# A change to a kernel

A Trainium2 kernel in raw Bass. Each change is traced through the code before it is run; then its result is given, and at the end why.

## The inputs

From the reference program:

~~~python
kernel_name = 'mk_perceiver_d2_seqx_r4_42bd12'
~~~

The reference program's inputs, by name, type and shape:

~~~text
x: float32 [1, 128, 256]
ctx_1024: float32 [1, 12544, 256]
mask_SxS_bc0: bool [128, 128]
L0_xattn_Wq: float32 [256, 256]
L0_xattn_Wk: float32 [256, 256]
L0_xattn_Wv: float32 [256, 256]
L0_xattn_hist_W: float32 [256, 512]
L0_xattn_hist_b: float32 [512]
L0_xattn_hist_ln_g: float32 [512]
L0_xattn_hist_ln_b: float32 [512]
L0_xattn_ctx_W1: float32 [512, 128]
L0_xattn_ctx_b1: float32 [128]
L0_xattn_ctx_W2: float32 [128, 1]
L0_xattn_ctx_b2: float32 [1]
L0_xattn_kg_W1: float32 [512, 256]
L0_xattn_kg_b1: float32 [256]
L0_xattn_kg_ln_g: float32 [256]
L0_xattn_kg_ln_b: float32 [256]
L0_xattn_kg_W2: float32 [256, 144]
L0_xattn_kg_b2: float32 [144]
L0_xattn_proj_W: float32 [256, 256]
L0_xattn_proj_b: float32 [256]
L0_attn_Wh: float32 [256, 256]
L0_attn_bh: float32 [256]
L0_attn_Wq: float32 [256, 256]
L0_attn_bq: float32 [256]
L0_attn_Wk: float32 [256, 256]
L0_attn_bk: float32 [256]
L0_attn_Wv: float32 [256, 256]
L0_attn_bv: float32 [256]
L0_attn_beta: float32 [256]
L0_attn_ln_w: float32 [256]
L0_attn_ln_b: float32 [256]
L0_attn_Wo: float32 [256, 256]
L0_attn_bo: float32 [256]
L0_ffn_Wg: float32 [16, 256]
L0_ffn_We_gate: float32 [16, 128, 256]
L0_ffn_We_up: float32 [16, 128, 256]
L0_ffn_We_down: float32 [16, 256, 128]
L0_ffn_Ws_gate: float32 [512, 256]
L0_ffn_Ws_up: float32 [512, 256]
L0_ffn_Ws_down: float32 [256, 512]
L0_ffn_Wsg: float32 [1, 256]
L1_xattn_Wq: float32 [256, 256]
L1_xattn_bq: float32 [256]
L1_xattn_Wo: float32 [256, 256]
L1_xattn_bo: float32 [256]
L1_attn_w_qkvff: float32 [1280, 256]
L1_attn_w_gated: float32 [256, 256]
L1_attn_b_gated: float32 [256]
L1_attn_w_proj: float32 [256, 256]
L1_attn_b_proj: float32 [256]
L1_attn_gn_w: float32 [256]
L1_attn_gn_b: float32 [256]
L1_attn_w_ff: float32 [256, 512]
L1_attn_rms_w: float32 [256]
L1_ffn_U1: float32 [256, 64]
L1_ffn_V1: float32 [64, 1024]
L1_ffn_b1: float32 [1024]
L1_ffn_U2: float32 [1024, 64]
L1_ffn_V2: float32 [64, 256]
L1_ffn_b2: float32 [256]
~~~

## The kernel

This version passes the check below. Parts that the changes do not touch are left out, as marked.

~~~python
from contextlib import ExitStack
import numpy as np
import concourse.bass as bass
from concourse import mybir
F32 = mybir.dt.float32
F32R = mybir.dt.float32r
U8 = mybir.dt.uint8
U32 = mybir.dt.uint32
ALU = mybir.AluOpType
ACT = mybir.ActivationFunctionType
AX_X = mybir.AxisListType.X
P = 128
# ... lines 13 to 15 left out
H = 16
HD = D // H
S = 12544
# ... lines 19 to 32 stand in the diff
NJ = S // SC
KT = SC // P
SW = SC // 2
# ... lines 36 to 48 left out
class Steps:
    def __init__(self, sem, names):
        self.sem, self.names, self.at = sem, names.split(), 0
    def done(self, ins, name):
        assert self.names[self.at] == name, (self.names[self.at], name)
        self.at += 1
        ins.then_inc(self.sem, 1)
    def wait(self, eng, name):
        eng.wait_ge(self.sem, self.names.index(name) + 1)
def wait_at(eng, sem, value):
    if isinstance(value, int) and value <= 0:
        return
    eng.wait_ge(sem, value)
# ... lines 62 to 64 left out
    before = n - 1
# ... lines 66 to 79 left out
def pack_columns(parts):
    at, out = 0, {}
    for name, width in parts:
# ... lines 83 to 105 left out
CONST_COLS, N_CONST = pack_columns([
    ("ident", P), ("same_head", P), ("shift_down", P), ("shift_up", P), ("sel_high", 4 * P), ("sel_low", 4 * P),
    ("iota", E), ("pair_rows", 2)])
HIST_COLS, N_HIST = pack_columns([
    ("W", KD * C2), ("W1", CT * P), ("W2", 1), ("b", CT), ("g", CT), ("beta", CT), ("b1", 1), ("b2", 1)])
L0_COLS, N_L0 = pack_columns([
    ("x_q", KD * D), ("x_k", KD * D), ("x_v", KD * D), ("x_proj", KD * D), ("kg1", CT * D), ("kg2", KD * H * 9),
    ("a_kvh", KD * 3 * D), ("a_q", KD * D), ("a_o", KD * D), ("gates", KD * (E + 1)), ("a_bq", KD),
    ("kg_g", D), ("kg_b", D), ("beta", D), ("ln_w", D), ("ln_b", D)])
L0_ROWS, N_ROWS0 = pack_columns([("kg_b1", D), ("kg_b2", H * 9), ("proj_b", D), ("a_kvh", 3 * D), ("a_bo", D)])
# ... lines 116 to 123 stand in the diff
    ("rms", D), ("gn_w", D), ("gn_b", D), ("u1", KD * 64), ("b1", FH // P), ("u2", FH // P * 64)])
L1_ROWS, N_ROWS1 = pack_columns([("b_gated", D), ("b_proj", D), ("b2", D)])
V_COLS, N_V = pack_columns([("v1", FH), ("v2", D)])
TABLE_COLS, N_TABLES = pack_columns([("cos", 2 * D), ("sin", 2 * D), ("decay", H * T)])
def constants():
    out = np.zeros((P, N_CONST), np.float32)
    def put(name, values):
        at, width = CONST_COLS[name]
        out[:, at:at + width] = values
# ... lines 133 to 149 left out
def tables():
    f = np.float32
    half = D // 2
    scale_vec = (np.arange(0, D, 2, dtype=f) + f(0.4 * D)) / f(1.4 * D)
    power = np.arange(-T // 2, T - T // 2, dtype=f) / f(128)
    scale = (scale_vec[None, :] ** power[:, None]).astype(f)
# ... lines 156 to 167 left out
def build_kernel(nc, ctx_t, x_in, mask_in, const_in, hist_in, l0_in, rows0_in, xw_in, x_bo_in, x_o_in, l1_in, rows1_in, v_in,
                 tables_in, out):
    with ExitStack() as outer:
        def sem(name):
            return outer.enter_context(nc.semaphore(name))
        def sb(name, shape, dt=F32, scope=outer):
            return scope.enter_context(nc.sbuf_tensor(name, shape, dt))
        bank = outer.enter_context(nc.psum_tensor("bank", [P, 8, 512], F32))
        const = sb("const", [P, N_CONST])
# ... lines 177 to 181 left out
        half_power = sb("half_power", [P, 2])
# ... lines 183 to 187 left out
        def part(tile, cols, name, k=None):
            at, width = cols[name]
            view = tile[:, at:at + width]
            return view if k is None else view.rearrange("p (k n) -> p k n", k=k)
        ident = part(const, CONST_COLS, "ident")
        same_head = part(const, CONST_COLS, "same_head")
# ... lines 194 to 203 stand in the diff
        w_high = sb("w_high", [P, KD, C2], F32R, scope=la)
        w_low = sb("w_low", [P, KD, C2], F32R, scope=la)
        w_mean = sb("w_mean", [P, KD], scope=la)
# ... lines 207 to 213 stand in the diff
        hc_low = sb("hc_low", [P, 2, KD, CH], F32R, scope=la)
# ... lines 215 to 231 stand in the diff
        keep = sb("keep", [P, T], scope=lb)
        hide = sb("hide", [P, T], scope=lb)
        q_blocks = sb("q_blocks", [P, KD, 8, T], scope=lb)
        kT = sb("kT", [P, KD, T], scope=lb)
        v0 = sb("v0", [P, D], scope=lb)
        att = sb("att", [P, 3, H, T + 2], scope=lb)
        conv = sb("conv", [P, H, T], scope=lb)
        tap_part = sb("tap_part", [P, H - DVE_HEADS, T], scope=lb)
        probT = sb("probT", [P, H, T], scope=lb)
# ... lines 241 to 247 stand in the diff
        kg_n = sb("kg_n", [P, D], scope=lb)
        kg_h = sb("kg_h", [P, D], scope=lb)
        kg_hT = sb("kg_hT", [P, KD, P], scope=lb)
        kern = sb("kern", [P, H, 9], scope=lb)
        kern_m = sb("kern_m", [P, H], scope=lb)
        s_max = sb("s_max", [P, H], scope=lb)
        s_sum = sb("s_sum", [P, H], scope=lb)
        o0 = sb("o0", [P, D], scope=lb)
        oT = sb("oT", [P, KD, T], scope=lb)
# ... lines 257 to 346 left out
        lf.close()
        v_hist = {name: part(hw, HIST_COLS, name) for name in HIST_COLS}
        w_raw = part(hw, HIST_COLS, "W", KD)
# ... lines 350 to 356 stand in the diff
        dve_s = Steps(sem("dve_steps"), DVE_STEPS)
        act_s = Steps(sem("act_steps"), ACT_STEPS)
# ... lines 359 to 369 stand in the diff
        c_max, c_red = sem("c_max"), sem("c_red")
        c_vt, c_val = sem("c_vt"), sem("c_val")
        c_new, c_nt, c_ntc = sem("c_new"), sem("c_nt"), sem("c_ntc")
        c_al, c_alx, c_rs, c_hm = sem("c_al"), sem("c_alx"), sem("c_rs"), sem("c_hm")
        c_a1 = sem("c_a1")
        c_q = [sem("c_q0"), sem("c_q1")]
        c_sc, c_exp = sem("c_sc"), sem("c_exp")
        c_wt, c_ev = sem("c_wt"), sem("c_ev")
        gates_passed = sem("gates_passed")
        c_ot, c_add = sem("c_ot"), sem("c_add")
        block = outer.enter_context(nc.Block())
        @block.sync
        def _(sp):
# ... lines 383 to 402 stand in the diff
            def load_ctx(j):
                wait_at(sp, c_high, j)
                wait_at(sp, c_low, j)
                sp.dma_start(s_raw[:, :, :], hist_src[:, :, bass.ds(j * SC, SC)]).then_inc(c_loaded, 16)
            for j in range(3):
                load_ctx(j)
            with sp.Fori(3, NJ) as j:
                load_ctx(j)
            sp.wait_ge(c_val, KT * NJ)
            sp.wait_ge(c_kl, 4 * NJ)
            for b in range(2):
                for q in range(4):
                    sp.wait_ge(c_stack[b][q], 48 * NJ // 2)
            sp.dma_start(w1[:, :], l1_in).then_inc(ld_l1, 16)
            sp.dma_start(rows1[:, :], rows1_in).then_inc(ld_l1, 16)
            sp.dma_start(v_w[:, :], v_in).then_inc(ld_l1, 16)
            sp.dma_start(x_o[:, :, :], x_o_in.rearrange("(k d) n -> d k n", d=HD)).then_inc(ld_xo, 16)
            sp.wait_ge(c_sc, PAIRS * (NJ - 1))
            sp.dma_start(tab[:, :], tables_in).then_inc(ld_l1, 16)
            dve_s.wait(sp, "x6")
            sp.dma_start(out, x[:, :]).then_inc(stored, 16)
            sp.wait_ge(stored, 16)
        @block.tensor
        def _(pe):
            def product(out_ap, pairs):
                for n, (lhs, rhs) in enumerate(pairs):
                    last = nc.tensor.matmul(out_ap, lhs, rhs, start=(n == 0), stop=(n == len(pairs) - 1))
                return last
            dve_s.wait(pe, "hist_constants")
# ... lines 432 to 440 stand in the diff
                    last = product(bank[:, 2 * b + half, (c % 2) * CH:(c % 2 + 1) * CH],
                                   [(w[:, k, cols], v[:, b, k]) for k in range(KD)
                                    for w, v in ((w_high, hc_high), (w_low, hc_high), (w_high, hc_low))])
                last.then_inc(h_proj, 1)
            def mean_square(n):
# ... lines 446 to 492 stand in the diff
                    last = nc.tensor.transpose(bank[:, at, k * P:(k + 1) * P], src[:, k * P:(k + 1) * P], ident)
                pe_s.done(last, name_out)
            def bias(rows, cols, name, lo=0, width=None):
                at, n = cols[name]
                width = n if width is None else width
                return (ones_row[0:1, :], rows[0:1, at + lo:at + lo + width])
            pe.wait_ge(ld_small, 32)
            pe.wait_ge(ld_l0, 16 * L0_PIECES)
# ... lines 501 to 604 left out
            def contract(r):
# ... lines 606 to 610 left out
                        last = nc.tensor.matmul(bank[:, 6 + n // 2, (n % 2) * D:(n % 2 + 1) * D], hid[:, r % 2, n],
                                                down[:, r * ER + n], start=True, stop=True)
                else:
# ... lines 614 to 619 stand in the diff
                for u in range(2 * r - 2, 2 * r):
                    if r == 1:
                        dve_s.wait(pe, "g_neg")
# ... lines 623 to 625 left out
                    keys_product(u // 4, u // 4, u % 4, at=u % 2)
# ... lines 627 to 631 left out
            pe.wait_ge(ld_xw, 32)
# ... lines 633 to 653 left out
            def turn_maxima(j, b):
                pe.wait_ge(c_new, j + 1)
                nc.tensor.transpose(bank[0:H, 7, 0:T], neg_max[:, b, :].bitcast(F32), ident).then_inc(c_nt, 1)
            def turn_sums(j, half):
                pe.wait_ge(c_ev, NG * j + 4 * half + 4)
# ... lines 659 to 667 left out
            def sums_read(j, half):
                return lambda: pe.wait_ge(c_add, 2 * j + half + 1)
# ... lines 670 to 685 left out
            def weigh(j, b, p):
# ... lines 687 to 689 left out
                for u in (2 * p, 2 * p + 1):
# ... lines 691 to 693 left out
                    for hh in range(2):
                        at = 32 * (2 * hh + k % 2)
# ... lines 696 to 767 left out
            pe.wait_ge(ld_xo, 16)
# ... lines 769 to 824 left out
            pe_s.done(product(bank[:, 5, 0:D], [(qT2[:, :], v2w), bias(rows1, L1_ROWS, "b2")]), "out6")
        @block.scalar
        def _(act):
            own = [0]
            def link(ins):
                own[0] += 1
                ins.then_inc(act_own, 1)
                act.wait_ge(act_own, own[0])
# ... lines 833 to 887 stand in the diff
            own[0] += 1
            act_s.done(A(v0[:, :], bank[:, 3, 0:D], ACT.Copy), "kv0")
            for n, name in ((0, "shift_down"), (1, "shift_up")):
                for b in range(4):
                    pe_s.wait(act, f"{name}{b}")
                    act_s.done(A(att[:, 2 * n, 4 * b:4 * b + 4, 1:T + 1],
                                 bank[:, b, :].rearrange("p (h t) -> p h t", t=T), ACT.Copy),
                               ("down0_", "up0_")[n] + str(b))
            dve_s.wait(act, "g_shift")
# ... lines 897 to 902 left out
            for h in range(H):
                if h == DVE_HEADS:
                    dve_s.wait(act, "s_max_rest")
                ins = A(conv[:, h, :], conv[:, h, :], ACT.Exp, bias=s_max[:, h:h + 1], accum_out=s_sum[:, h:h + 1])
# ... lines 907 to 918 left out
            def keys_high(j, b, n, u, at=7):
# ... lines 920 to 924 left out
                A(k_high[:, b, m, w * SW:(w + 1) * SW], bank[:, at, 0:SW], ACT.Identity,
                  bias=xb[:, m:m + 1]).then_inc(c_kh, 1)
            for r in range(E // ER + 1):
# ... lines 928 to 932 left out
                if r == 1:
                    act.wait_ge(ld_xw, 32)
# ... lines 935 to 937 left out
            def value_copy(j, b, k):
# ... lines 939 to 943 left out
                A(v, bank[:, 7, 0:D].rearrange("p (h c) -> p h c", c=HD), ACT.Copy).then_inc(c_val, 1)
            def exponentials(j, b, p):
                act.wait_ge(c_sc, PAIRS * j + p + 1)
                wait_at(act, c_wt, PAIRS * j + p - NPB + 1)
                A(prob[:, p % NPB, :, :], bank[:, bank_of(EXP_BANKS, p), :].rearrange("p (u t) -> p u t", u=2),
                  ACT.Exp).then_inc(c_exp, 1)
            def sums_copy(j, g):
                act.wait_ge(c_wt, PAIRS * j + (KT * g + KT - 1) // 2 + 1)
                wait_at(act, c_ot, 2 * (j - 1) + g // 4 + 1)
                A(o_part[:, g, :], bank[:, 2 + g % 2, 0:T], ACT.Copy).then_inc(c_ev, 1)
            def rescale(j):
                act.wait_ge(c_al, j + 1)
                wait_at(act, c_rs, j)
                A(alpha[:, :], alpha_log[:, :], ACT.Exp).then_inc(c_alx, 1)
# ... lines 958 to 988 left out
            b1 = part(w1, L1_COLS, "b1")
            for c in range(FH // P):
                ins = A(hT[:, c, :], bank[:, 2 + c // 4, (c % 4) * T:(c % 4 + 1) * T], ACT.Gelu_apprx_tanh,
                        bias=b1[:, c:c + 1])
            act_s.done(ins, "hT")
        @block.gpsimd
        def _(pool):
            TT = nc.gpsimd.tensor_tensor
            nc.gpsimd.memset(half_power[:, 0:1], -0.5).then_inc(pool_own, 1)
            pool_s.done(nc.gpsimd.memset(half_power[:, 1:2], 0.5), "half_power")
            pool.wait_ge(pool_own, 1)
            pool_s.wait(pool, "half_power")
            pool.wait_ge(ld_const, 16)
            def low_part(n, b):
                pool.wait_ge(h_high, n + 1)
# ... lines 1004 to 1027 stand in the diff
                pool_s.done(TT(to, of, half_power[:, which:which + 1].broadcast_to([P, n]), ALU.pow), name_out)
            power("var1", "rstd1", rstd[:, :], var_eps[:, :])
            power("var_kg", "rstd_kg", rstd[:, :], var_eps[:, :])
# ... lines 1031 to 1033 left out
            def link(ins):
                passed[0] += 1
                ins.then_inc(pool_own, 1)
                pool.wait_ge(pool_own, passed[0])
# ... lines 1038 to 1049 left out
            def context_low(j):
                pool.wait_ge(c_high, j + 1)
                TT(s_low[:, :, :], s_raw[:, :, :], s_high[:, :, :].bitcast(F32), ALU.subtract).then_inc(c_low, 1)
            def gate(number):
                wait_at(pool, gates_passed, number)
                TT(gate_cell[:, :], half_power[0:1, 0:1], half_power[0:1, 0:1], ALU.mult).then_inc(gates_passed, 1)
# ... lines 1056 to 1101 left out
        def _(dve):
            V = nc.vector
            own = [0]
            def link(ins):
                own[0] += 1
                ins.then_inc(dve_own, 1)
                dve.wait_ge(dve_own, own[0])
            def done(ins, name):
                dve_s.done(ins, name)
# ... lines 1111 to 1117 stand in the diff
            link(V.tensor_reduce(w_mean[:, :], w_raw, AX_X, ALU.add))
            link(V.tensor_scalar(w_mean[:, :], w_mean[:, :], 1.0 / C2, None, ALU.mult))
            link(V.tensor_tensor(w_centered[:, :, :], w_raw, w_mean[:, :].unsqueeze(2).broadcast_to([P, KD, C2]),
                                 ALU.subtract))
            link(V.tensor_copy(w_high[:, :, :], w_centered[:, :, :]))
            link(V.tensor_tensor(w_low[:, :, :], w_centered[:, :, :], w_high[:, :, :].bitcast(F32), ALU.subtract))
            link(V.tensor_copy(w2_wide[:, :], v_hist["W2"].broadcast_to([P, P])))
# ... lines 1125 to 1207 stand in the diff
                src = x if src is None else src
                link(V.bn_stats(stats6[:, :], src))
                link(V.bn_aggr(mv[:, :], stats6[:, :]))
                done(V.tensor_scalar(var_eps[:, :], mv[:, 1:2], LN_EPS, None, ALU.add), f"var{n}")
                pool_s.wait(dve, f"rstd{n}")
            def norm_turn(n):
                layer_norm(n, x[:, :])
                done(V.tensor_scalar(xn[:, :], x[:, :], mv[:, 0:1], rstd[:, :], ALU.subtract, ALU.mult), f"xn{n}")
# ... lines 1216 to 1219 left out
            dve.wait_ge(ld_small, 32)
# ... lines 1221 to 1229 left out
            def head_blocks(out, b, m, name=None):
                ins = V.tensor_tensor(out[:, m], b.unsqueeze(1).broadcast_to([P, 8, T]),
                                      head_col.unsqueeze(2).broadcast_to([P, 8, T]), ALU.mult)
                link(ins) if name is None else done(ins, name)
            head_blocks(q_blocks, bank[:, 1, 0:T], 0)
            head_blocks(q_blocks, bank[:, 1, T:2 * T], 1, "q_blocks0")
            for b in range(4):
                pe_s.wait(dve, f"scores0_{b}")
                done(V.scalar_tensor_tensor(out=att[:, 1, 4 * b:4 * b + 4, 1:T + 1],
                                            in0=bank[:, 4 + b, :].rearrange("p (h t) -> p h t", t=T), scalar=HD ** -0.5,
# ... lines 1240 to 1254 stand in the diff
            layer_norm("_kg", bank[:, 4, 0:D])
            link(V.tensor_scalar(kg_n[:, :], bank[:, 4, 0:D], mv[:, 0:1], rstd[:, :], ALU.subtract, ALU.mult))
            link(V.tensor_tensor(kg_n[:, :], kg_n[:, :], part(w0, L0_COLS, "kg_g"), ALU.mult))
            done(V.tensor_tensor(kg_n[:, :], kg_n[:, :], part(w0, L0_COLS, "kg_b"), ALU.add), "kg_n")
# ... lines 1259 to 1262 left out
            link(V.tensor_reduce(kern_m[:, :], kp, AX_X, ALU.max))
# ... lines 1264 to 1271 left out
            for tap in range(9):
                for h in range(DVE_HEADS):
                    src = att[:, tap // 3, h, tap % 3:tap % 3 + T]
                    if tap == 0:
                        ins = V.tensor_scalar(conv[:, h, :], src, kern[:, h, 0:1], None, ALU.mult)
                    else:
                        dve.wait_ge(dve_own, own[0] - DVE_HEADS + 1)
                        ins = V.scalar_tensor_tensor(out=conv[:, h, :], in0=src, scalar=kern[:, h, tap:tap + 1],
                                                     in1=conv[:, h, :], op0=ALU.mult, op1=ALU.add)
                    ins.then_inc(dve_own, 1)
                    own[0] += 1
            dve.wait_ge(dve_own, own[0])
# ... lines 1284 to 1304 left out
            dve.wait_ge(ld_xw, 32)
# ... lines 1306 to 1314 left out
            def keys_low(j, b, u, at=7):
                m, w = divmod(u, 2)
                dve.wait_ge(c_kh, 4 * j + u + 1)
                V.scalar_tensor_tensor(out=k_low[:, b, m, w * SW:(w + 1) * SW], in0=bank[:, at, 0:SW],
                                       scalar=xb[:, m:m + 1], in1=k_high[:, b, m, w * SW:(w + 1) * SW].bitcast(F32),
                                       op0=ALU.add, op1=ALU.subtract).then_inc(c_kl, 1)
# ... lines 1321 to 1323 left out
            link(V.tensor_tensor(h_beta[:, :], bank[:, 3, 0:D], part(w0, L0_COLS, "beta"), ALU.add))
# ... lines 1325 to 1366 left out
            def mix(r):
                pe_s.wait(dve, f"contract{r}")
                last = r == E // ER
                for n in range(1 if last else ER):
                    w = s_gate[:, :] if last else score[:, r * ER + n:r * ER + n + 1]
                    ins = V.scalar_tensor_tensor(out=x[:, :], in0=bank[:, 6 + n // 2, (n % 2) * D:(n % 2 + 1) * D],
# ... lines 1373 to 1407 left out
            def reduce_unit(j, v):
# ... lines 1409 to 1412 left out
                V.tensor_reduce(unit_max[:, h, w:w + 1], bank[:, bank_of(MAX_BANKS, v), 0:SW], AX_X, ALU.max, negate=True).then_inc(c_red, 1)
            def new_maxima(j, b, n):
# ... lines 1415 to 1423 left out
                V.tensor_tensor(alpha_log[:, :], neg_max[:, b, :].bitcast(F32), neg_max[:, 1 - b, :].bitcast(F32),
                                ALU.subtract).then_inc(c_al, 1)
# ... lines 1426 to 1434 left out
            def add_sums(j, half):
                dve.wait_ge(c_ot, 2 * j + half + 1)
                dve.wait_ge(c_rs, j + 1)
                wait_at(dve, c_add, 2 * j + half)
                a = acc[:, 4 * half:4 * half + 4]
                parts = bank[:, 7, :].rearrange("p (g q c) -> p g q c", g=4, q=4)
                V.tensor_tensor(a, a, parts[:, :, 0:4:2, 0:VW], ALU.add).then_inc(c_a1, 1)
                dve.wait_ge(c_a1, 2 * j + half + 1)
                V.tensor_tensor(a, a, parts[:, :, 1:4:2, 0:VW], ALU.add).then_inc(c_add, 1)
# ... lines 1444 to 1540 left out
def kernel(**inputs):
# ... lines 1542 to 1552 left out
    X, A, F = "L0_xattn_", "L0_attn_", "L0_ffn_"
# ... lines 1554 to 1557 left out
    l0 = np.concatenate([
        tiles(a[X + "Wq"]), tiles(a[X + "Wk"]), tiles(a[X + "Wv"]), tiles(a[X + "proj_W"]), tiles(a[X + "kg_W1"]),
        tiles(a[X + "kg_W2"]), tiles(kvh), tiles(a[A + "Wq"][:, by_head]), tiles(a[A + "Wo"][by_head, :]),
        tiles(np.concatenate([a[F + "Wg"].T, a[F + "Wsg"].T], 1)), column(a[A + "bq"][by_head]),
        row(a[X + "kg_ln_g"]), row(a[X + "kg_ln_b"]), row(a[A + "beta"][by_head]), row(a[A + "ln_w"][by_head]),
        row(a[A + "ln_b"][by_head])], 1)
    rows0 = np.concatenate([a[X + "kg_b1"], a[X + "kg_b2"], a[X + "proj_b"]]
                           + [a[A + n][by_head] for n in ("bk", "bv", "bh")] + [a[A + "bo"]])[None]
    ffn = np.concatenate([
# ... lines 1567 to 1574 stand in the diff
    xw = np.concatenate([tiles(a[C + "Wq"].T[:, order]), column(a[C + "bq"][order])], 1)
    l1 = np.concatenate([
        tiles(qkvff[:, :3 * D]), tiles(qkvff[:, 3 * D:]), tiles(a[R + "w_gated"].T), tiles(a[R + "w_proj"].T),
        tiles(a[R + "w_ff"].T), row(a[R + "rms_w"]), row(a[R + "gn_w"]), row(a[R + "gn_b"]), tiles(a[L + "U1"]),
        column(a[L + "b1"]), tiles(a[L + "U2"])], 1)
    rows1 = np.concatenate([a[R + "b_gated"], a[R + "b_proj"], a[L + "b2"]])[None]
    arrays = {
        "ctx_t": a["ctx_1024"][0].T, "x": a["x"][0], "mask": a["mask_SxS_bc0"].view(np.uint32), "const": constants(),
        "hist": hist, "l0": l0, "rows0": rows0, "xw": xw, "x_bo": a[C + "bo"][None], "x_o": a[C + "Wo"].T, "l1": l1, "rows1": rows1,
# ... lines 1584 to 1592 left out
~~~

## The check

Each version is built for the chip and then run in the instruction-level simulator with its race detector on. The run must end, and the outputs must be finite and agree with the reference within bounds. A version can fail by a data race, a semaphore race, a deadlock, NaN or inf, wrong values, a read of memory that it has not written, or a refusal by the build. The simulator fills memory that was never written with NaN and refuses most reads of bytes that still belong to an earlier tile.

## Change 1, to the kernel above

~~~diff
--- before.py
+++ after.py
@@ -19,14 +19,18 @@
 LN_EPS = 1e-5
 NEG = -1.0e30
 MIN_START = -3.0e38
-CH = 224
+CH = 256
 NCH = S // CH
-GC = 4
-NGR = NCH // GC
+HB = CH // 2
+PW = 2 * CH
+NP = -(-NCH // 2)
+GC = 8
+GP = GC // 2
+NGR = -(-NCH // GC)
 GW = GC * CH
-HB = CH // 2
 C2 = 512
 CT = C2 // P
+SUM_AT, MAX_COL, N_STAT = 2 * CT, 2 * CT + 1, 2 * CT + 2
 DVE_HEADS = 12
 ROW_TOKENS = D // HD
 SC = 896
@@ -116,8 +120,10 @@
 FFN_COLS, N_FFN = pack_columns([
     ("gate", KD * E * P), ("up", KD * E * P), ("down", E * D), ("s_gate", KD * 4 * P), ("s_up", KD * 4 * P),
     ("s_down", 4 * D)])
-L0_PIECES = NCH - 8
-L0_PIECE = -(-(N_L0 + N_FFN) // L0_PIECES)
+L0_PIECES = 6
+L0_PIECE = -(-N_L0 // L0_PIECES)
+FFN_PIECES = 4
+FFN_PIECE = N_FFN // FFN_PIECES
 XW_COLS, N_XW = pack_columns([("x_w", KD * D), ("x_b", KD)])
 L1_COLS, N_L1 = pack_columns([
     ("qkv", KD * 3 * D), ("ff", KD * 2 * D), ("gated", KD * D), ("proj", KD * D), ("w_ff", CT * D),
@@ -194,10 +200,9 @@
         head_col = same_head.rearrange("p (h d) -> p h d", d=HD)[:, :, 0]
         iota = part(const, CONST_COLS, "iota")
         ab = ExitStack()
-        w_l0 = sb("w_l0", [P, L0_PIECES * L0_PIECE], scope=ab)
-        w0, wf = w_l0[:, 0:N_L0], w_l0[:, N_L0:N_L0 + N_FFN]
+        w0 = sb("w_l0", [P, N_L0], scope=ab)
         rows0 = sb("rows0", [1, N_ROWS0], scope=ab)
-        group_stats = sb("group_stats", [P, NGR, 6], scope=ab)
+        group_stats = sb("group_stats", [P, NGR, N_STAT], scope=ab)
         la = ExitStack()
         hw = sb("hw", [P, N_HIST], scope=la)
         w_centered = sb("w_centered", [P, KD, C2], scope=la)
@@ -207,7 +212,6 @@
         b_mean = sb("b_mean", [P, 1], scope=la)
         b_centered = sb("b_centered", [P, CT], scope=la)
         inv_width = sb("inv_width", [P, P], scope=la)
-        all_ones = sb("all_ones", [P, P], scope=la)
         w2_wide = sb("w2_wide", [P, P], scope=la)
         hc_raw = sb("hc_raw", [P, 2, KD, CH], scope=la)
         hc_high = sb("hc_high", [P, 2, KD, CH], F32R, scope=la)
@@ -215,17 +219,16 @@
         square = sb("square", [P, CT, CH], scope=la)
         square2 = sb("square2", [P, 2, CH], scope=la)
         square1 = sb("square1", [P, CH], scope=la)
-        h_var = sb("h_var", [HB, 2], scope=la)
-        h_rstd = sb("h_rstd", [HB, 2], scope=la)
-        h_diag = sb("h_diag", [HB, 2, HB], scope=la)
+        h_var = sb("h_var", [P, 2], scope=la)
+        h_rstd = sb("h_rstd", [P, 2], scope=la)
         rstd_wide = sb("rstd_wide", [P, CH], scope=la)
-        normed = sb("normed", [P, 2, CT, CH], scope=la)
+        normed = sb("normed", [P, 2, CT, PW], scope=la)
         eh = sb("eh", [P, 2, CT, GW], scope=la)
-        hidden = sb("hidden", [P, CH], scope=la)
+        hidden = sb("hidden", [P, PW], scope=la)
         logits = sb("logits", [P, 2, GW], scope=la)
-        weight = sb("weight", [P, 2, GW], scope=la)
-        stat = sb("stat", [P, 2, 6], scope=la)
+        pair_max = sb("pair_max", [P, 2, GP], scope=la)
         la.close()
+        wf = sb("w_ffn", [P, N_FFN], scope=ab)
         lb = ExitStack()
         mask_bytes = sb("mask_bytes", [P, T // 4], U32, scope=lb)
         masked = sb("masked", [P, T], scope=lb)
@@ -241,7 +244,7 @@
         g_max = sb("g_max", [P, 1], scope=lb)
         g_w = sb("g_w", [P, NGR], scope=lb)
         g_sum = sb("g_sum", [P, NGR], scope=lb)
-        g_cc = sb("g_cc", [P, NGR, CT], scope=lb)
+        g_cc = sb("g_cc", [P, NGR, 2 * CT], scope=lb)
         g_one = sb("g_one", [P, 1], scope=lb)
         cc = sb("cc", [P, CT], scope=lb)
         cc_wide = sb("cc_wide", [P, CT, P], scope=lb)
@@ -350,7 +353,7 @@
         w1_hist = part(hw, HIST_COLS, "W1", CT)
         ld_const, ld_hist, ld_small = sem("ld_const"), sem("ld_hist"), sem("ld_small")
         ld_l0, ld_mask, ld_l1 = sem("ld_l0"), sem("ld_mask"), sem("ld_l1")
-        ld_xw, ld_xo = sem("ld_xw"), sem("ld_xo")
+        ld_xw, ld_xo, ld_ffn = sem("ld_xw"), sem("ld_xo"), sem("ld_ffn")
         stored = sem("stored")
         dve_own, act_own, pool_own = sem("dve_own"), sem("act_own"), sem("pool_own")
         pe_s = Steps(sem("pe_steps"), PE_STEPS)
@@ -359,11 +362,19 @@
         pool_s = Steps(sem("pool_steps"), POOL_STEPS)
         h_loaded = [sem("h_loaded0"), sem("h_loaded1")]
         h_high, h_low, h_proj, h_sq = sem("h_high"), sem("h_low"), sem("h_proj"), sem("h_sq")
-        h_add2, h_add1, h_ms, h_ve, h_rs, h_dg = (sem("h_add2"), sem("h_add1"), sem("h_ms"), sem("h_ve"), sem("h_rs"),
-                                                  sem("h_dg"))
+        h_add2, h_add1, h_ms, h_ve, h_rs = sem("h_add2"), sem("h_add1"), sem("h_ms"), sem("h_ve"), sem("h_rs")
         h_bc, h_rw, h_nm, h_eh = sem("h_bc"), sem("h_rw"), sem("h_nm"), sem("h_eh")
         h_w1, h_hid, h_w2, h_lg = sem("h_w1"), sem("h_hid"), sem("h_w2"), sem("h_lg")
-        h_gm, h_p, h_ws, h_st = sem("h_gm"), sem("h_p"), sem("h_ws"), sem("h_st")
+        h_gm, h_p, h_ws = sem("h_gm"), sem("h_p"), sem("h_ws")
+        def pair_width(i):
+            return min(PW, S - i * PW)
+        def pairs_of(group):
+            return range(GP * group, min(GP * group + GP, NP))
+        def pieces_of(group):
+            width = min(GW, S - group * GW)
+            return [(half, c, min(GW // 2, width - half * GW // 2)) for half in range(-(-width // (GW // 2)))
+                    for c in range(CT)]
+        PIECES = sum(len(pieces_of(g)) for g in range(NGR))
         c_loaded, c_high, c_low = sem("c_loaded"), sem("c_high"), sem("c_low")
         c_proj, c_kh, c_kl = sem("c_proj"), sem("c_kh"), sem("c_kl")
         c_stack = [[sem(f"c_stack{b}{q}") for q in range(4)] for b in range(2)]
@@ -383,20 +394,24 @@
             sp.dma_start(const[:, :], const_in).then_inc(ld_const, 16)
             sp.dma_start(hw[:, :], hist_in).then_inc(ld_hist, 16)
             hist_src = ctx_t.rearrange("(k p) s -> p k s", p=P)
-            def load_chunk(n, b):
+            def load_chunk(n):
                 wait_at(sp, h_low, n - 1)
-                sp.dma_start(hc_raw[:, b], hist_src[:, :, bass.ds(n * CH, CH)]).then_inc(h_loaded[b], 16)
-            for n in range(8):
-                load_chunk(n, n % 2)
-            sp.dma_start(x[:, :], x_in).then_inc(ld_small, 16)
-            sp.dma_start(rows0[:, :], rows0_in).then_inc(ld_small, 16)
-            with sp.Fori(0, NCH // 8 - 1) as i:
-                for r in range(8):
-                    load_chunk(8 * i + (8 + r), r % 2)
-                    piece = bass.ds((8 * i + r) * L0_PIECE, L0_PIECE)
-                    sp.dma_start(w_l0[:, piece], l0_in[:, piece]).then_inc(ld_l0, 16)
+                sp.dma_start(hc_raw[:, n % 2], hist_src[:, :, n * CH:(n + 1) * CH]).then_inc(h_loaded[n % 2], 16)
+            for n in range(NCH):
+                load_chunk(n)
+                if n == 7:
+                    sp.dma_start(x[:, :], x_in).then_inc(ld_small, 16)
+                    sp.dma_start(rows0[:, :], rows0_in).then_inc(ld_small, 16)
+                if n % 6 == 5 and n // 6 - 1 in range(L0_PIECES):
+                    lo = (n // 6 - 1) * L0_PIECE
+                    hi = min(lo + L0_PIECE, N_L0)
+                    sp.dma_start(w0[:, lo:hi], l0_in[:, lo:hi]).then_inc(ld_l0, 16)
             dve_s.wait(sp, "history_done")
             sp.dma_start(mask_bytes[:, :], mask_in).then_inc(ld_mask, 16)
+            for n in range(FFN_PIECES):
+                lo = n * FFN_PIECE
+                sp.dma_start(wf[:, lo:lo + FFN_PIECE],
+                             l0_in[:, N_L0 + lo:N_L0 + lo + FFN_PIECE]).then_inc(ld_ffn, 16)
             dve_s.wait(sp, "x1")
             sp.dma_start(x_wts[:, :], xw_in).then_inc(ld_xw, 16)
             sp.dma_start(x_bo[:, :], x_bo_in).then_inc(ld_xw, 16)
@@ -432,9 +447,10 @@
             pe.wait_ge(ld_hist, 16)
             pe_s.done(product(bank[:, 4, 0:CT], [(inv_width[:, :], v_hist["b"])]), "bias_mean")
             dve_s.wait(pe, "hist_weights")
-            def project(n, b, half):
+            def project(n, half):
+                b = n % 2
                 if half == 0:
-                    wait_at(pe, h_low, n + 1)
+                    pe.wait_ge(h_low, n + 1)
                 wait_at(pe, h_nm, CT * (n - 2) + 2 * half + 2)
                 for c in (2 * half, 2 * half + 1):
                     cols = slice(c * P, (c + 1) * P)
@@ -446,47 +462,45 @@
                 pe.wait_ge(h_add1, n + 1)
                 wait_at(pe, h_ve, n)
                 for s in range(2):
-                    last = nc.tensor.matmul(bank[0:HB, 4, s:s + 1], square1[:, s * HB:(s + 1) * HB],
+                    last = nc.tensor.matmul(bank[:, 7, s:s + 1], square1[:, s * HB:(s + 1) * HB],
                                             inv_width[:, 0:1], start=True, stop=True)
                 last.then_inc(h_ms, 1)
             def spread_rstd(n):
-                pe.wait_ge(h_dg, n + 1)
+                pe.wait_ge(h_rs, n + 1)
                 wait_at(pe, h_rw, n)
                 for s in range(2):
-                    last = nc.tensor.matmul(bank[:, 5, s * HB:(s + 1) * HB], all_ones[0:HB, :], h_diag[:, s, :],
-                                            start=True, stop=True)
+                    last = nc.tensor.matmul(bank[:, 4, s * HB:(s + 1) * HB], h_rstd[:, s:s + 1].broadcast_to([P, P]),
+                                            ident, start=True, stop=True)
                 last.then_inc(h_bc, 1)
-            def weight_hidden(n, gb, k):
-                pe.wait_ge(h_eh, CT * n + CT)
-                wait_at(pe, h_hid, n)
-                product(bank[:, 6, 0:CH], [(w1_hist[:, c, :], eh[:, gb, c, k * CH:(k + 1) * CH])
-                                           for c in range(CT)]).then_inc(h_w1, 1)
-            def weight_logit(n):
-                pe.wait_ge(h_hid, n + 1)
-                wait_at(pe, h_lg, n)
-                nc.tensor.matmul(bank[:, 7, 0:CH], w2_wide[:, :], hidden[:, :], start=True, stop=True).then_inc(h_w2, 1)
-            def history_slot(n, s, last=NCH - 1):
-                def here(lag):
-                    return not isinstance(n, int) or 0 <= n - lag <= last
-                if here(0):
-                    project(n, s % 2, 0)
-                if here(1):
+            def weight_hidden(i, part_of):
+                gb, at, width = i // GP % 2, i % GP * PW, pair_width(i)
+                pe.wait_ge(h_eh, CT * i + 2 * part_of + 2)
+                if part_of == 0:
+                    wait_at(pe, h_hid, i)
+                for c in (2 * part_of, 2 * part_of + 1):
+                    last = nc.tensor.matmul(bank[:, 5, 0:width], w1_hist[:, c, :], eh[:, gb, c, at:at + width],
+                                            start=(c == 0), stop=(c == CT - 1))
+                if part_of == 1:
+                    last.then_inc(h_w1, 1)
+            def weight_logit(i):
+                width = pair_width(i)
+                pe.wait_ge(h_hid, i + 1)
+                wait_at(pe, h_lg, i)
+                nc.tensor.matmul(bank[:, 6, 0:width], w2_wide[:, :], hidden[:, 0:width],
+                                 start=True, stop=True).then_inc(h_w2, 1)
+            for n in range(NCH + 6):
+                if n < NCH:
+                    project(n, 0)
+                if 1 <= n <= NCH:
                     mean_square(n - 1)
-                if here(0):
-                    project(n, s % 2, 1)
-                if here(3):
-                    weight_logit(n - 3)
-                if here(1):
+                if n < NCH:
+                    project(n, 1)
+                if 1 <= n <= NCH:
                     spread_rstd(n - 1)
-                if here(2):
-                    weight_hidden(n - 2, (s - 2) % 8 // GC, (s - 2) % GC)
-            for n in range(8):
-                history_slot(n, n)
-            with pe.Fori(0, NCH // 8 - 1) as i:
-                for r in range(8):
-                    history_slot(8 * i + (8 + r), r)
-            for n in range(NCH, NCH + 4):
-                history_slot(n, n % 8)
+                if n % 2 == 0 and 0 <= n // 2 - 3 < NP:
+                    weight_logit(n // 2 - 3)
+                if 0 <= n // 2 - 2 < NP:
+                    weight_hidden(n // 2 - 2, n % 2)
             def turn(name_in, src, name_out, at=0, banks=None):
                 dve_s.wait(pe, name_in)
                 for k in range(KD):
@@ -614,6 +628,7 @@
                     last = product(bank[:, 6, 0:D], [(hid[:, r % 2, n], sdown[:, n]) for n in range(4)])
                 pe_s.done(last, f"contract{r}")
             ROUNDS = E // ER + 1
+            pe.wait_ge(ld_ffn, 16 * FFN_PIECES)
             expand(0)
             for r in range(1, ROUNDS):
                 expand(r)
@@ -833,55 +848,55 @@
             A = nc.scalar.activation
             act.wait_ge(ld_hist, 16)
             dve_s.wait(act, "hist_weights")
-            def hide_act(n):
-                act.wait_ge(h_w1, n + 1)
-                wait_at(act, h_w2, n)
-                A(hidden[:, :], bank[:, 6, 0:CH], ACT.Gelu, bias=v_hist["b1"]).then_inc(h_hid, 1)
-            def features(n, gb, k, group):
-                for c in range(CT):
-                    if k == 0:
-                        wait_at(act, h_ws, CT * (group - 2) + c + 1)
-                    act.wait_ge(h_nm, CT * n + c + 1)
-                    A(eh[:, gb, c, k * CH:(k + 1) * CH], normed[:, k % 2, c, :], ACT.Gelu,
-                      bias=v_hist["beta"][:, c:c + 1], scale=v_hist["g"][:, c:c + 1]).then_inc(h_eh, 1)
-            def squares(n, b):
-                wait_at(act, h_add2, n)
-                for c in range(CT):
-                    if c % 2 == 0:
-                        act.wait_ge(h_proj, 2 * n + c // 2 + 1)
-                    ins = A(square[:, c, :], bank[:, 2 * b + c // 2, (c % 2) * CH:(c % 2 + 1) * CH], ACT.Square,
+            def hide_act(i):
+                width = pair_width(i)
+                act.wait_ge(h_w1, i + 1)
+                wait_at(act, h_w2, i)
+                A(hidden[:, 0:width], bank[:, 5, 0:width], ACT.Gelu, bias=v_hist["b1"]).then_inc(h_hid, 1)
+            def features(i, c):
+                group, at, width = i // GP, i % GP * PW, pair_width(i)
+                if at % (GW // 2) == 0:
+                    wait_at(act, h_ws, 2 * CT * (group - 2) + CT * (at // (GW // 2)) + c + 1)
+                act.wait_ge(h_nm, CT * min(2 * i + 1, NCH - 1) + c + 1)
+                A(eh[:, group % 2, c, at:at + width], normed[:, i % 2, c, 0:width], ACT.Gelu,
+                  bias=v_hist["beta"][:, c:c + 1], scale=v_hist["g"][:, c:c + 1]).then_inc(h_eh, 1)
+            def squares(n, half):
+                act.wait_ge(h_proj, 2 * n + half + 1)
+                if half == 0:
+                    wait_at(act, h_add2, n)
+                for c in (2 * half, 2 * half + 1):
+                    ins = A(square[:, c, :], bank[:, 2 * (n % 2) + half, (c % 2) * CH:(c % 2 + 1) * CH], ACT.Square,
                             bias=b_centered[:, c:c + 1])
                 ins.then_inc(h_sq, 1)
             def widen(n):
                 act.wait_ge(h_bc, n + 1)
                 wait_at(act, h_nm, CT * n)
-                A(rstd_wide[:, :], bank[:, 5, 0:CH], ACT.Copy).then_inc(h_rw, 1)
-            def weights(group, gb):
+                A(rstd_wide[:, :], bank[:, 4, 0:CH], ACT.Copy).then_inc(h_rw, 1)
+            def weights(group):
+                gb, width = group % 2, min(GW, S - group * GW)
                 act.wait_ge(h_gm, group + 1)
-                wait_at(act, h_ws, CT * (group - 1))
-                wait_at(act, h_st, group - 1)
-                A(weight[:, gb, :], logits[:, gb, :], ACT.Exp, bias=stat[:, gb, 5:6],
-                  accum_out=stat[:, gb, 4:5]).then_inc(h_p, 1)
-            def history_slot(n, s, group, last=NCH - 1):
-                def here(lag):
-                    return not isinstance(n, int) or 0 <= n - lag <= last
-                if here(3):
-                    hide_act(n - 3)
-                if here(2):
-                    features(n - 2, (s - 2) % 8 // GC, (s - 2) % GC, group(s - 2))
-                if s % GC == 3 and here(7):
-                    weights(group(s - 7), (s - 7) % 8 // GC)
-                if here(0):
-                    squares(n, s % 2)
-                if here(1):
+                A(logits[:, gb, 0:width], logits[:, gb, 0:width], ACT.Exp,
+                  bias=group_stats[:, group, MAX_COL:MAX_COL + 1],
+                  accum_out=group_stats[:, group, SUM_AT:SUM_AT + 1]).then_inc(h_p, 1)
+            for n in range(NCH + 7):
+                i, second = n // 2 - 1, n % 2 == 0
+                if second:
+                    i -= 1
+                if n % 2 == 0 and 0 <= n // 2 - 3 < NP:
+                    hide_act(n // 2 - 3)
+                if 0 <= i < NP:
+                    features(i, 2 * second)
+                if n < NCH:
+                    squares(n, 0)
+                if 0 <= i < NP:
+                    features(i, 2 * second + 1)
+                if 1 <= n <= NCH:
                     widen(n - 1)
-            for n in range(8):
-                history_slot(n, n, lambda s: s // GC)
-            with act.Fori(0, NCH // 8 - 1) as i:
-                for r in range(8):
-                    history_slot(8 * i + (8 + r), r, lambda s: 2 * i + (2 + s // GC))
-            for n in range(NCH, NCH + 5):
-                history_slot(n, n % 8, lambda s: NCH // GC + s // GC)
+                if n < NCH:
+                    squares(n, 1)
+                if n % GC == 6 and n // GC >= 1 and n // GC - 1 < NGR - 1:
+                    weights(n // GC - 1)
+            weights(NGR - 1)
             pe_s.wait(act, "qkv0")
             dve_s.wait(act, "history_done")
             A(kT[:, :, :], bank[:, 2, 0:D].rearrange("p (m t) -> p m t", m=KD), ACT.Copy).then_inc(act_own, 1)
@@ -1004,24 +1019,13 @@
                 TT(hc_low[:, b], hc_raw[:, b], hc_high[:, b].bitcast(F32), ALU.subtract).then_inc(h_low, 1)
             def deviation(n):
                 pool.wait_ge(h_ve, n + 1)
-                TT(h_rstd[:, :], h_var[:, :], half_power[0:HB, 0:1].broadcast_to([HB, 2]), ALU.pow).then_inc(h_rs, 1)
-                pool.wait_ge(h_rs, n + 1)
                 wait_at(pool, h_bc, n)
-                TT(h_diag[:, :, :], const[0:HB, 0:HB].unsqueeze(1).broadcast_to([HB, 2, HB]),
-                   h_rstd[:, :].unsqueeze(2).broadcast_to([HB, 2, HB]), ALU.mult).then_inc(h_dg, 1)
-            def history_slot(m, s, last=NCH - 1):
-                if not isinstance(m, int) or 0 <= m - 2 <= last:
-                    wait_at(pool, h_dg, m - 2)
+                TT(h_rstd[:, :], h_var[:, :], half_power[:, 0:1].broadcast_to([P, 2]), ALU.pow).then_inc(h_rs, 1)
+            for m in range(NCH + 2):
+                if 0 <= m - 2:
                     deviation(m - 2)
-                if not isinstance(m, int) or m <= last:
-                    low_part(m, s % 2)
-            for m in range(8):
-                history_slot(m, m)
-            with pool.Fori(0, NCH // 8 - 1) as i:
-                for r in range(8):
-                    history_slot(8 * i + (8 + r), r)
-            for m in range(NCH, NCH + 2):
-                history_slot(m, m % 8)
+                if m < NCH:
+                    low_part(m, m % 2)
             def power(name_in, name_out, to, of, which=0):
                 dve_s.wait(pool, name_in)
                 n = of.shape[1]
@@ -1111,7 +1115,7 @@
                 dve_s.wait(dve, name)
             V.memset(ones_row[:, :], 1.0).then_inc(dve_own, 1)
             V.memset(ones[:, :], 1.0).then_inc(dve_own, 1)
-            V.memset(all_ones[:, :], 1.0).then_inc(dve_own, 1)
+            V.memset(group_stats[:, :, :], 0.0).then_inc(dve_own, 1)
             own[0] += 3
             done(V.memset(inv_width[:, :], 1.0 / C2), "hist_constants")
             dve.wait_ge(ld_hist, 16)
@@ -1125,83 +1129,71 @@
             pe_s.wait(dve, "bias_mean")
             link(V.tensor_reduce(b_mean[:, :], bank[:, 4, 0:CT], AX_X, ALU.add))
             done(V.tensor_scalar(b_centered[:, :], v_hist["b"], b_mean[:, :], None, ALU.subtract), "hist_weights")
-            def high_part(m, b):
-                dve.wait_ge(h_loaded[b], h_round(m))
-                wait_at(dve, h_proj, 2 * (m - 1))
-                V.tensor_copy(hc_high[:, b], hc_raw[:, b]).then_inc(h_high, 1)
-            def h_round(m):
-                return 16 * (m // 2 + 1)
+            def high_part(n):
+                dve.wait_ge(h_loaded[n % 2], 16 * (n // 2 + 1))
+                wait_at(dve, h_proj, 2 * (n - 1))
+                V.tensor_copy(hc_high[:, n % 2], hc_raw[:, n % 2]).then_inc(h_high, 1)
             def variance(n):
                 dve.wait_ge(h_ms, n + 1)
                 wait_at(dve, h_rs, n)
-                V.tensor_scalar(h_var[:, :], bank[0:HB, 4, 0:2], LN_EPS, None, ALU.add).then_inc(h_ve, 1)
+                V.tensor_scalar(h_var[:, :], bank[:, 7, 0:2], LN_EPS, None, ALU.add).then_inc(h_ve, 1)
             def add_squares(n):
-                dve.wait_ge(h_sq, n + 1)
+                dve.wait_ge(h_sq, 2 * n + 2)
                 wait_at(dve, h_add1, n)
                 V.tensor_tensor(square2[:, :, :], square[:, 0:2, :], square[:, 2:4, :], ALU.add).then_inc(h_add2, 1)
                 dve.wait_ge(h_add2, n + 1)
                 wait_at(dve, h_ms, n)
                 V.tensor_tensor(square1[:, :], square2[:, 0, :], square2[:, 1, :], ALU.add).then_inc(h_add1, 1)
-            def normalise(n, b, half):
+            def normalise(n, half):
+                b, at = n % 2, n % 2 * CH
                 dve.wait_ge(h_rw, n + 1)
                 for c in (2 * half, 2 * half + 1):
-                    wait_at(dve, h_eh, CT * (n - 2) + c + 1)
-                    V.scalar_tensor_tensor(out=normed[:, b, c, :],
+                    wait_at(dve, h_eh, CT * (n // 2 - 2) + c + 1)
+                    V.scalar_tensor_tensor(out=normed[:, n // 2 % 2, c, at:at + CH],
                                            in0=bank[:, 2 * b + half, (c % 2) * CH:(c % 2 + 1) * CH],
                                            scalar=b_centered[:, c:c + 1], in1=rstd_wide[:, :],
                                            op0=ALU.add, op1=ALU.mult).then_inc(h_nm, 1)
-            def logit(n, gb, k, group):
-                dve.wait_ge(h_w2, n + 1)
-                if k == 0:
-                    wait_at(dve, h_p, group - 1)
+            def logit(i):
+                group, at, width = i // GP, i % GP * PW, pair_width(i)
+                gb = group % 2
+                dve.wait_ge(h_w2, i + 1)
+                if i % GP == 0:
+                    wait_at(dve, h_ws, 2 * CT * (group - 1))
                     wait_at(dve, h_gm, group - 1)
-                V.tensor_scalar(logits[:, gb, k * CH:(k + 1) * CH], bank[:, 7, 0:CH], v_hist["b2"], None,
-                                ALU.add).then_inc(h_lg, 1)
-                if k == GC - 1:
-                    dve.wait_ge(h_lg, n + 1)
-                    wait_at(dve, h_st, group - 1)
-                    V.tensor_reduce(stat[:, gb, 5:6], logits[:, gb, :], AX_X, ALU.max, negate=True).then_inc(h_gm, 1)
-            def weighted_sum(group, gb, c):
+                V.tensor_scalar(logits[:, gb, at:at + width], bank[:, 6, 0:width], v_hist["b2"], None, ALU.add,
+                                ALU.max, accum_out=pair_max[:, gb, i % GP:i % GP + 1]).then_inc(h_lg, 1)
+                if i == pairs_of(group)[-1]:
+                    dve.wait_ge(h_lg, i + 1)
+                    V.tensor_reduce(group_stats[:, group, MAX_COL:MAX_COL + 1], pair_max[:, gb, 0:i % GP + 1], AX_X,
+                                    ALU.max, negate=True).then_inc(h_gm, 1)
+            def weighted_sum(group, half, c, width):
+                gb, lo = group % 2, half * GW // 2
                 dve.wait_ge(h_p, group + 1)
-                wait_at(dve, h_st, group - 1)
-                V.tensor_tensor_reduce(eh[:, gb, c, :], eh[:, gb, c, :], weight[:, gb, :], 1.0, 0.0, ALU.mult, ALU.add,
-                                       stat[:, gb, c:c + 1]).then_inc(h_ws, 1)
-            def store_stats(group, gb):
-                dve.wait_ge(h_ws, CT * group + CT)
-                V.tensor_copy(group_stats[:, bass.ds(group, 1), :], stat[:, gb:gb + 1, :]).then_inc(h_st, 1)
-            def history_slot(m, s, group, last=NCH - 1):
-                def here(lag, hi=last):
-                    return not isinstance(m, int) or 0 <= m - lag <= hi
-                if here(2):
-                    variance(m - 2)
-                if here(0):
-                    high_part(m, s % 2)
-                for lag, cs in ((9, (0, 1)), (10, (2, 3))):
-                    if (s - lag) % GC == 0 and here(lag):
-                        for c in cs:
-                            weighted_sum(group(s - lag), (s - lag) % 8 // GC, c)
-                if (s - 12) % GC == 0 and here(12):
-                    store_stats(group(s - 12), (s - 12) % 8 // GC)
-                if here(4):
-                    logit(m - 4, (s - 4) % 8 // GC, (s - 4) % GC, group(s - 4))
-                if here(2):
-                    normalise(m - 2, s % 2, 0)
-                if here(1):
-                    add_squares(m - 1)
-                if here(2):
-                    normalise(m - 2, s % 2, 1)
-            for m in range(16):
-                history_slot(m, m % 8, lambda s: m // 8 * 2 + s // GC)
-            loop_round = [None]
-            with dve.Fori(0, NCH // 8 - 2) as i:
-                def h_round(m):
-                    return 64 * i + loop_round[0]
-                for r in range(8):
-                    loop_round[0] = 16 * ((16 + r) // 2 + 1)
-                    history_slot(8 * i + (16 + r), r, lambda s: 2 * i + (4 + s // GC))
-            for m in range(NCH, NCH + 9):
-                history_slot(m, m - NCH, lambda s: NCH // GC + s // GC)
-            dve.wait_ge(h_st, NGR)
+                part_of = eh[:, gb, c, lo:lo + width]
+                V.tensor_tensor_reduce(part_of, part_of, logits[:, gb, lo:lo + width], 1.0, 0.0, ALU.mult, ALU.add,
+                                       group_stats[:, group, half * CT + c:half * CT + c + 1]).then_inc(h_ws, 1)
+            high_part(0)
+            for n in range(NCH + 7):
+                if n + 1 < NCH:
+                    high_part(n + 1)
+                if n % 2 == 1 and 0 <= n // 2 - 3 < NP:
+                    logit(n // 2 - 3)
+                group, piece = divmod(n - 2 * GC + 1, GC)
+                if 0 <= group and n < NCH:
+                    weighted_sum(group, *pieces_of(group)[piece])
+                if 0 <= n - 1 < NCH:
+                    normalise(n - 1, 0)
+                if n < NCH:
+                    add_squares(n)
+                if 0 <= n - 1 < NCH:
+                    normalise(n - 1, 1)
+                if n < NCH:
+                    variance(n)
+            for at in range(NCH - 2 * GC + 1, GC * NGR):
+                group, piece = divmod(at, GC)
+                if piece < len(pieces_of(group)):
+                    weighted_sum(group, *pieces_of(group)[piece])
+            dve.wait_ge(h_ws, PIECES)
             dve.wait_ge(pe_s.sem, 1)
             done(V.memset(g_one[:, :], 0.0), "history_done")
             def layer_norm(n, src=None):
@@ -1240,15 +1232,15 @@
                                             in1=keep[:, :].unsqueeze(1).broadcast_to([P, 4, T]),
                                             op0=ALU.mult, op1=ALU.mult), f"att0_{b}")
             gs = group_stats
-            link(V.tensor_reduce(g_max[:, :], gs[:, :, 5], AX_X, ALU.min))
-            done(V.tensor_scalar(g_w[:, :], gs[:, :, 5], g_max[:, :], -1.0, ALU.subtract, ALU.mult), "g_shift")
+            link(V.tensor_reduce(g_max[:, :], gs[:, :, MAX_COL], AX_X, ALU.min))
+            done(V.tensor_scalar(g_w[:, :], gs[:, :, MAX_COL], g_max[:, :], -1.0, ALU.subtract, ALU.mult), "g_shift")
             act_s.wait(dve, "g_w")
-            link(V.tensor_tensor(g_sum[:, :], g_w[:, :], gs[:, :, 4], ALU.mult))
+            link(V.tensor_tensor(g_sum[:, :], g_w[:, :], gs[:, :, SUM_AT], ALU.mult))
             link(V.tensor_reduce(g_one[:, :], g_sum[:, :], AX_X, ALU.add))
             link(V.reciprocal(g_one[:, :], g_one[:, :]))
-            link(V.tensor_tensor(g_cc[:, :, :], gs[:, :, 0:CT], g_w[:, :].unsqueeze(2).broadcast_to([P, NGR, CT]),
+            link(V.tensor_tensor(g_cc[:, :, :], gs[:, :, 0:2 * CT], g_w[:, :].unsqueeze(2).broadcast_to([P, NGR, 2 * CT]),
                                  ALU.mult))
-            link(V.tensor_reduce(cc[:, :], g_cc[:, :, :].rearrange("p g c -> p c g"), AX_X, ALU.add))
+            link(V.tensor_reduce(cc[:, :], g_cc[:, :, :].rearrange("p g (h c) -> p c (g h)", c=CT), AX_X, ALU.add))
             link(V.tensor_scalar(cc[:, :], cc[:, :], g_one[:, :], None, ALU.mult))
             done(V.tensor_copy(cc_wide[:, :, :], cc[:, :].unsqueeze(2).broadcast_to([P, CT, P])), "cc_wide")
             pe_s.wait(dve, "kg1")
@@ -1567,8 +1559,7 @@
         tiles(a[F + "We_gate"].reshape(E * P, D).T), tiles(a[F + "We_up"].reshape(E * P, D).T),
         a[F + "We_down"].transpose(2, 0, 1).reshape(P, E * D), tiles(a[F + "Ws_gate"].T), tiles(a[F + "Ws_up"].T),
         tiles(a[F + "Ws_down"].T)], 1)
-    spare = np.zeros((P, L0_PIECES * L0_PIECE - N_L0 - N_FFN), np.float32)
-    l0 = np.concatenate([l0, ffn, spare], 1)
+    l0 = np.concatenate([l0, ffn], 1)
     C, R, L = "L1_xattn_", "L1_attn_", "L1_ffn_"
     order = head_columns()
     qkvff = a[R + "w_qkvff"].T
~~~

### Trace

1. The diff in order.
   - Constants: `CH` 256, so NCH = 49, HB = 128, PW = 512, NP = 25, GC = 8, GP = 4, NGR = 7, GW = 2048, CT = 4. `SUM_AT` = 8, `MAX_COL` = 9, `N_STAT` = 10.
   - Weights: `w_l0` is split into `w0` (six pieces, `ld_l0`) and `wf` (four pieces, `ld_ffn`, placed after `la.close()`).
   - Buffers: `group_stats` holds 10 columns. `normed`, `eh`, `hidden` and `logits` are widened. `weight`, `stat`, `h_diag` and `all_ones` go. `pair_max` is new.
   - Semaphores: `h_dg` and `h_st` go, `ld_ffn` comes. Helpers `pair_width`, `pairs_of`, `pieces_of` and `PIECES` are new.
   - Sync: unrolled chunk loads.
   - Tensor: mean square to bank 7, rstd spread to bank 4, hidden to bank 5, logit to bank 6; hidden and logit now go by pairs.
   - Scalar: `features(i, c)`, split `squares`, `weights` in place on `logits`.
   - Pool: `deviation` on 128 partitions without the diagonal.
   - Vector: `high_part` one chunk ahead, per-pair `logit` with an accumulator, per-piece `weighted_sum`, and a tail loop after the main loop.
   - Later: `g_cc` has 8 columns; the host drops the padding.

2. Are the chunk buffers safe? `load_chunk(n)` waits `h_low` n−1, so chunk n−2 has been split before its slot is refilled. `high_part(n)` waits `h_proj` 2(n−1), so the projection of n−2 has finished with `hc_high` and `hc_low`. The pool's low part waits `h_high` n+1, which carries that order to `hc_low`. Two loads on one `h_loaded` semaphore never overlap, since load n+2 waits `h_low` n+1, which follows the wait on load n.

3. Do the PSUM banks collide? `project(n, half)` fills bank 2(n%2)+half after `h_nm` shows that `normalise(n-2)` has read that bank. `squares(n, half)` waits `h_proj` 2n+half+1, and `normalise(n)` follows it through `h_sq`, the sums, `h_ms`, `h_ve`, `h_rs`, `h_bc` and `h_rw`. Bank 7 is held by `h_ve`, bank 4 by `h_rw`, bank 5 by `h_hid`, bank 6 by `h_lg`. The two 256-column groups in one projection bank run one after the other, so the `first_mm` clearing that the Trainium skill's PSUM page describes spoils no open group.

4. Is the new rstd spread right? `h_rstd[:, s:s + 1].broadcast_to([P, P])` as stationary against `ident` gives sum over k of rstd[k]·ident[k, n] = rstd[n] in every row. That is the value wanted, with K = M = N = 128.

5. Can the pipeline advance at a middle trip, n = 20?
   - Vector step 20 runs `normalise(19, 0)`, which needs `h_rw` 20, from `widen(19)` in scalar step 20.
   - That needs `h_bc` 20, from `spread_rstd(19)` in tensor step 20, which needs `h_rs` 20, from pool m = 21 after vector's `variance(19)` in step 19.
   - `variance(20)` needs `mean_square(20)` in tensor step 21 behind `project(21, 0)`. Its `h_low` 22 comes from `high_part(21)` at the head of vector step 20, and its `h_nm` 78 from `normalise(19, 0)`, earlier in the same vector step.
   - Nothing circles here.

6. The pair stages: `features(i, ·)` runs at scalar steps 2i+3 and 2i+4, `weight_hidden(i, ·)` at tensor steps 2i+4 and 2i+5, `hide_act(i)` at scalar step 2i+6, `weight_logit(i)` at tensor step 2i+6, `logit(i)` at vector step 2i+7. Each takes its input from an earlier place. For the first pair `features(0, 0)` waits `h_nm` 5, supplied by `normalise(1, 0)` at vector step 2.

7. The group stages. `logit(4g+3)` raises `h_gm` at vector step 8g+13, `weights(g)` runs at scalar step 8g+14, and pieces run from vector step 8g+15:
   `group, piece = divmod(n - 2 * GC + 1, GC)`
   `if 0 <= group and n < NCH:`
   At n = 15 this is (0, 0); at n = 22, (0, 7). The reuse wait in `features` is `h_ws` at 8(group−2) + 4·(half) + c + 1. For i = 8 (group 2), scalar steps 19 and 20 want 1 to 4, given by vector steps 15 to 18. That is met.

8. Does the end still match? The guard `n < NCH` stops the pieces at n = 48. There divmod(33, 8) = (4, 1), so by the end of step 48 the vector queue has issued 4·8 + 2 = 34 increments of `h_ws`. The rest stand in `for at in range(NCH - 2 * GC + 1, GC * NGR)`, starting at 34, after the whole main loop, which runs to n = 55.

9. What wants more than 34 before that tail? Pair 24 is in group 6, at = 0, so `wait_at(act, h_ws, 2 * CT * (group - 2) + CT * (at // (GW // 2)) + c + 1)` asks 32 + c + 1.
   - Scalar step 51: c = 0 and 1 want 33 and 34, met.
   - Scalar step 52: c = 2 wants 35, c = 3 wants 36.
   `wait_at` skips only values at or below zero, so 35 is a real wait. The scalar queue stops at `features(24, 2)`.

10. Can the vector queue get past its loop to issue piece 35? Steps 49, 51 and 53 run `logit(21)`, `logit(22)` and `logit(23)`. `logit(23)` needs `hide_act(23)`, which stands at the head of scalar step 52, before the stuck feature, so it passes. Step 55 runs `logit(24)`, whose first line `dve.wait_ge(h_w2, i + 1)` wants 25. That comes from `weight_logit(24)` at tensor step 54, which needs `hide_act(24)` at scalar step 54. Tensor is itself held at step 53, where `weight_hidden(24, 1)` wants `h_eh` 100, since c = 2 was never written. So vector waits on tensor, tensor on scalar, and scalar on vector's increment 35, queued behind that wait.

11. Is there a second, independent block? In `logit(24)`, i % GP == 0 gives `wait_at(dve, h_ws, 2 * CT * (group - 1))` = 8·5 = 40. The vector queue has issued 34 of them, and the other six come later on that same queue. Even with the scalar wait met, this line blocks its own queue. No other engine increments `h_ws`.

12. The remaining places. `pieces_of(6)` has width 256, giving four pieces, and `PIECES` = 52 matches the tail's filter. Its unused second-half columns are zeroed by the new memset of `group_stats`. `wf` overlays the history buffers, but its DMAs follow `history_done`, and tensor waits `ld_ffn` 64. `eh` takes 65,536 bytes per partition; the outer buffers are left out, so the space total cannot be formed. The accumulator form of `tensor_scalar` uses SBUF outputs and one PSUM input, and the Trainium skill's PSUM page limits only a second PSUM tensor input.

13. Weighing: no race or illegal operand appears in the printed lines. The stop at `features(24, 2)` holds on every schedule, since the missing increments sit later on a queue that is itself blocked. The forecast is a deadlock near the end of the history pass.

Verdict before the run: it deadlocks (chance of passing: 3 in 100).

### Result

The version deadlocked.

~~~text
DeadlockException: Deadlock detected!
simulate(): machine quiescent with 15 timeline(s) still parked — deadlock:
  Core 0: PE waits for ACT, ACT waits for DVE, DVE waits for PE.
  The program has branches, so an instruction said to be still to come may never run.
  Core 0: PE is stuck at I-2165 (Matmult, kernel.py:481): h_eh (Sem131) is 98 and must be >= 100. ACT I-6185 (Activation, kernel.py:861) would add 1, but comes 1 instruction after I-6184, where ACT is stuck; 1 more instruction would add to it.
  Core 0: ACT is stuck at I-6184 (EventSemaphore, just before kernel.py:861): h_ws (Sem138) is 34 and must be >= 35. DVE I-11037 (ISA, kernel.py:1173) would add 1, but comes 4 instructions after I-9216, where DVE is stuck; 17 more instructions would add to it.
  Core 0: DVE is stuck at I-9216 (EventSemaphore, just before kernel.py:1163): h_w2 (Sem134) is 24 and must be >= 25. PE I-2169 (Matmult, kernel.py:489) would add 1, but comes 3 instructions after I-2165, where PE is stuck.
  Core 0: PL is stuck at I-7564 (TensorTensor, kernel.py:1032): dve_steps (Sem114) is 2 and must be >= 4. DVE I-9258 (Memset, kernel.py:1198) would add 1, but comes 40 instructions after I-9216, where DVE is stuck; 78 more inst
~~~

## Trying a fix

Steps 8 to 11 found this: ACT's h_ws 34 short of 35 is `features(24, 2)`, DVE's h_w2 24 of 25 is `logit(24)`, PE's h_eh 98 of 100 is `weight_hidden(24, 1)`. Pieces 34 to 39 must precede `logit(24)`, clearing step 11's 40 too.

~~~diff
--- before.py
+++ after.py
@@ -1180,5 +1180,5 @@
                     logit(n // 2 - 3)
                 group, piece = divmod(n - 2 * GC + 1, GC)
-                if 0 <= group and n < NCH:
+                if 0 <= group:
                     weighted_sum(group, *pieces_of(group)[piece])
                 if 0 <= n - 1 < NCH:
@@ -1190,5 +1190,5 @@
                 if n < NCH:
                     variance(n)
-            for at in range(NCH - 2 * GC + 1, GC * NGR):
+            for at in range(NCH + 7 - 2 * GC + 1, GC * NGR):
                 group, piece = divmod(at, GC)
                 if piece < len(pieces_of(group)):
~~~

Steps 49 and 50 now supply `h_ws` 35 and 36, and step 54 supplies 40 before `logit(24)`. Step 55 issues piece 40, whose `h_p` 6 comes from `weights(5)` after `logit(23)`. The tail starts at 41, so the total stays 52 and no piece is repeated. No buffer grows. The remaining risk is a fault after `history_done`, in left-out lines, or a wrong value from the accumulator form. Chance of passing: 84 in 100.

The patched version passed the check.

The pass bears out the cause: both waits of `logit(24)` and `features(24, 2)` are now met, and no later fault showed on this run. It does not prove the chip's behaviour, as the patched version was not run on a chip. The patch cures the fault by placing sums 34 to 40 in the drain steps. It adds no wait and gives up no part of the change. The two hunks were only tested together.

## Why change 1 failed

The rule comes from the code: each engine's queue runs in order, and `wait_ge` holds it until the semaphore reaches its value, so an increment queued behind a wait cannot help to meet it. Before the change, the drain slots `range(NCH, NCH + 9)` still issued the weighted sums between the other stages, so no sum was put off until after the loop.

A chip would hang too (not run): the semaphore cycle is in the program, and the Trainium skill's overview page says that the engines synchronise only through semaphores.

The trace in hindsight. The forecast of a deadlock was right, and by the real cause. Steps 8 to 10 decided it.

Step 11's second block is real in the code, but DVE parked one wait earlier, so the message does not show it. The patched version lacks this fault too: 40 sums, indices 0 to 39, precede the wait for 40, exactly enough.

Step 12 left the space total open because lines are left out; the failing program reached the simulator, and the patched version with the same buffers passed.

To carry over. When a software-pipelined loop gets drain steps and some work is cut at the main count and moved after the loop, count the increments issued by the cut and compare them with every wait the drain steps still make, on that queue and on the others.
